# A change to a kernel

A Trainium2 kernel in Tile for eight cores. Each change is traced through the code before it is run; then its result is given, and at the end why.

## The reference

~~~python
import numpy as np
import jax
import jax.numpy as jnp
def _softmax(x, axis=-1):
    return jax.nn.softmax(x, axis=axis)
def _gelu(x):
    return jax.nn.gelu(x, approximate=True)
def _silu(x):
    return jax.nn.silu(x)
def _sigmoid(x):
    return jax.nn.sigmoid(x)
def _layernorm(x, axis=-1, eps=1e-05):
    m = jnp.mean(x, axis=axis, keepdims=True)
    v = jnp.var(x, axis=axis, keepdims=True)
    return (x - m) / jnp.sqrt(v + eps)
def _scatter_add(tgt, idx, src, axis=0):
    return tgt.at[idx].add(src)
def _segment_sum(src, seg, n):
    return jax.ops.segment_sum(src, seg, n)
kernel_name = 'mk_xattn_seq_d1_seqx_r8_24beea'
def setup_float32(seed: int=0):
    np.random.seed(seed)
    _w = jnp.asarray
    def _rec_inputs():
        import jax
        import jax.numpy as jnp
        _rk = jax.random.key(0)
        x = -0.000719 + 1.001 * jax.random.normal(jax.random.fold_in(_rk, 1), (4, 256, 160), jnp.float32)
        _lenS = 256 - jax.random.randint(jax.random.fold_in(_rk, 7), (4,), 0, max(1, 256 // 4) + 1, jnp.int32)
        _lenS2 = 1601 - jax.random.randint(jax.random.fold_in(_rk, 8), (4,), 0, max(1, 1601 // 4) + 1, jnp.int32)
        _ctx_2048P = jax.random.normal(jax.random.fold_in(_rk, 11), (4, 16, 256), jnp.float32)
        _ctx_2048c = jax.random.dirichlet(jax.random.fold_in(_rk, 511), 0.3 * jnp.ones((16,), jnp.float32), (4, 1601))
        _ctx_2048t = jnp.einsum('bsk,bkd->bsd', _ctx_2048c, _ctx_2048P)
        _ctx_2048t = _ctx_2048t * jax.lax.rsqrt(jnp.mean(jnp.square(_ctx_2048t)) + 1e-12) * 0.953939
        ctx_2048 = 0.00257118 + 0.99863 * (_ctx_2048t + 0.3 * jax.random.normal(jax.random.fold_in(_rk, 611), (4, 1601, 256), jnp.float32))
        fside_S_0 = jax.random.uniform(jax.random.fold_in(_rk, 12), (256,), jnp.float32, 0.0, 0.999706)
        return (x, ctx_2048, fside_S_0)
    x, ctx_2048, fside_S_0 = _rec_inputs()
    def _L0_xattn_setup():
        import jax, jax.numpy as jnp
        import numpy as np
        HEADS = 20
        NUM_TOKENS = 4
        IP_SCALE = 1.0
        SEM_SCALE = 0.5
        RESCALE = 1.0
        EPS = 1e-12
        def _l2norm(x, axis=-1):
            n = jnp.sqrt(jnp.sum(x * x, axis=axis, keepdims=True))
            return x / jnp.maximum(n, EPS)
        key = jax.random.key(0)
        ks = jax.random.split(key, 10)
        B, S, C = (2, 128, 160)
        T, E = (81, 256)
        inp = {'hidden_states': jax.random.normal(ks[0], (B, S, C), jnp.float32), 'encoder_hidden_states': jax.random.normal(ks[1], (B, T, E), jnp.float32), 'spatial_mask': jax.random.uniform(ks[2], (S,), jnp.float32), 'W_q': jax.random.normal(ks[3], (C, C), jnp.float32) * C ** (-0.5), 'W_k': jax.random.normal(ks[4], (E, C), jnp.float32) * E ** (-0.5), 'W_v': jax.random.normal(ks[5], (E, C), jnp.float32) * E ** (-0.5), 'W_k_ip': jax.random.normal(ks[6], (E, C), jnp.float32) * E ** (-0.5), 'W_v_ip': jax.random.normal(ks[7], (E, C), jnp.float32) * E ** (-0.5), 'W_out': jax.random.normal(ks[8], (C, C), jnp.float32) * C ** (-0.5), 'b_out': jnp.zeros((C,), jnp.float32)}
        return inp
    _L0_xattn_all = _L0_xattn_setup()
    _L0_xattn_in = {k: v for k, v in _L0_xattn_all.items() if k in ('W_q', 'W_k', 'W_v', 'W_k_ip', 'W_v_ip', 'W_out', 'b_out')}
    del _L0_xattn_all
    return {'x': x, 'ctx_2048': ctx_2048, 'fside_S_0': fside_S_0, 'L0_xattn_W_q': _L0_xattn_in['W_q'], 'L0_xattn_W_k': _L0_xattn_in['W_k'], 'L0_xattn_W_v': _L0_xattn_in['W_v'], 'L0_xattn_W_k_ip': _L0_xattn_in['W_k_ip'], 'L0_xattn_W_v_ip': _L0_xattn_in['W_v_ip'], 'L0_xattn_W_out': _L0_xattn_in['W_out'], 'L0_xattn_b_out': _L0_xattn_in['b_out']}
def reference_float32(x, ctx_2048, fside_S_0, L0_xattn_W_q, L0_xattn_W_k, L0_xattn_W_v, L0_xattn_W_k_ip, L0_xattn_W_v_ip, L0_xattn_W_out, L0_xattn_b_out):
    import jax
    import jax.numpy as jnp
    def _L0_xattn_ref(hidden_states, encoder_hidden_states, spatial_mask, W_q, W_k, W_v, W_k_ip, W_v_ip, W_out, b_out):
        import jax, jax.numpy as jnp
        import numpy as np
        HEADS = 20
        NUM_TOKENS = 4
        IP_SCALE = 1.0
        SEM_SCALE = 0.5
        RESCALE = 1.0
        EPS = 1e-12
        def _l2norm(x, axis=-1):
            n = jnp.sqrt(jnp.sum(x * x, axis=axis, keepdims=True))
            return x / jnp.maximum(n, EPS)
        B, S, C = hidden_states.shape
        H = HEADS
        Dh = C // H
        attn_scale = Dh ** (-0.5)
        residual = hidden_states
        text_ehs = encoder_hidden_states[:, :-NUM_TOKENS]
        ip_ehs = encoder_hidden_states[:, -NUM_TOKENS:]
        def heads(x):
            return x.reshape(B, -1, H, Dh).transpose(0, 2, 1, 3)
        q = heads(hidden_states @ W_q)
        k_t = heads(text_ehs @ W_k)
        v_t = heads(text_ehs @ W_v)
        scores_t = jnp.einsum('bhsd,bhtd->bhst', q, k_t) * attn_scale
        probs_t = jax.nn.softmax(scores_t, axis=-1)
        text_out = jnp.einsum('bhst,bhtd->bhsd', probs_t, v_t)
        text_out = text_out.transpose(0, 2, 1, 3).reshape(B, S, C)
        k_ip = heads(ip_ehs @ W_k_ip)
        v_ip = heads(ip_ehs @ W_v_ip)
        attn_scores = jnp.einsum('bhsd,bhnd->bhsn', q, k_ip) * attn_scale
        qsem = jnp.einsum('bhst,bte->bhse', probs_t, text_ehs)
        qsem = _l2norm(qsem)
        ip_n = _l2norm(ip_ehs)
        sem = jnp.einsum('bhse,bne->bhsn', qsem, ip_n)
        sem = jax.lax.stop_gradient(sem)
        fused = attn_scores + SEM_SCALE * sem
        probs_ip = jax.nn.softmax(fused, axis=-1)
        probs_ip = probs_ip * spatial_mask[None, None, :, None]
        ip_out = jnp.einsum('bhsn,bhnd->bhsd', probs_ip, v_ip)
        ip_out = ip_out.transpose(0, 2, 1, 3).reshape(B, S, C)
        out = text_out + IP_SCALE * ip_out
        out = out @ W_out + b_out
        out = out + residual
        return out / RESCALE
    x = _L0_xattn_ref(x, ctx_2048, fside_S_0, L0_xattn_W_q, L0_xattn_W_k, L0_xattn_W_v, L0_xattn_W_k_ip, L0_xattn_W_v_ip, L0_xattn_W_out, L0_xattn_b_out)
    return x
_drawn_inputs = setup_float32
def setup_float32(seed=0):
    import zlib
    import numpy as np
    out = dict(_drawn_inputs(seed))
    spreads = {'L0_xattn_b_out': (0.0, 0.1)}
    factors = {}
    for name, (base, spread) in spreads.items():
        noise = np.random.default_rng([zlib.crc32(name.encode()), seed]).standard_normal(out[name].shape)
        drawn = base * np.exp(spread * noise) if base else spread * noise
        out[name] = jnp.asarray(drawn.astype(out[name].dtype))
    for name, factor in factors.items():
        out[name] = (out[name] * factor).astype(out[name].dtype)
    return out
def setup_inputs():
    return {k: jnp.asarray(v).astype(jnp.bfloat16) for k, v in setup_float32(0).items()}
def reference(**inputs):
    out = reference_float32(**{k: v.astype(jnp.float32) for k, v in inputs.items()})
    return jax.tree.map(lambda v: v.astype(jnp.bfloat16), out)
~~~

## The kernel

This version passes the check below.

~~~python
import numpy as np
import concourse.bass as bass
import concourse.tile as tile
from concourse import mybir
from concourse.libnrt import PhysicalAddress, get_dma_mask_from_physical, logical_to_physical_core_id
BF = mybir.dt.bfloat16
F32 = mybir.dt.float32
AF = mybir.ActivationFunctionType
OP = mybir.AluOpType
AX = mybir.AxisListType
NG, NJ = 5, 3
NQ = 3
W = 280
UW = 269
SCALE = 8.0 ** -0.5
LN_SCALE = float(2.0 ** 20)
PRE = "ffff a f aa a f a f 22 f a f a 2 a aa 3 aa 3 22 a 2 a 2 3 a 33 3 2 3"
POST = ("3 2 3 2 3 2", "3 3")
LIMIT = 70.0
def input_shard_spec():
    b = ("core_a", "core_b")
    return {"x": (b, None, None), "ctx_2048": (b, None, None),
            "L0_xattn_W_q": (None, "hbm"), "L0_xattn_W_k": (None, "hbm"), "L0_xattn_W_v": (None, "hbm"),
            "L0_xattn_W_k_ip": (None, "hbm"), "L0_xattn_W_v_ip": (None, "hbm"), "L0_xattn_W_out": ("hbm", None)}
def kernel(tc, ins, outs):
    nc = tc.nc
    out = outs[0]
    x, ctx, fs = ins["x"], ins["ctx_2048"], ins["fside_S_0"]
    wq, wk, wv = ins["L0_xattn_W_q"], ins["L0_xattn_W_k"], ins["L0_xattn_W_v"]
    wki, wvi = ins["L0_xattn_W_k_ip"], ins["L0_xattn_W_v_ip"]
    wo, bo = ins["L0_xattn_W_out"], ins["L0_xattn_b_out"]
    from contextlib import ExitStack
    with ExitStack() as es:
        sb = es.enter_context(tc.tile_pool(name="sb", bufs=1))
        wk_pool = es.enter_context(tc.tile_pool(name="wkp", bufs=2))
        ps = es.enter_context(tc.tile_pool(name="ps", bufs=1, space=bass.MemoryType.PSUM))
        vcopy, acopy, pcopy = nc.vector.tensor_copy, nc.scalar.copy, nc.gpsimd.tensor_copy
        def bank(shape, dt=F32, name="bk", tag="ub"):
            return ps.tile(shape, dt, name=name, tag=tag, bufs=2)
        EC = [sb.tile([128, 12, W], BF, name=f"EC{c}") for c in range(2)]
        main = ctx[0, 0:1536, :].rearrange("(p c) e -> p c e", c=12)
        eye = sb.tile([128, 128], BF, name="eye")
        m16 = sb.tile([128, 4, 4], F32, name="m16")
        maskt = sb.tile([128, 4], F32, name="maskt")
        MK = sb.tile([128, 4, 128], BF, name="MK")
        xt = sb.tile([128, 2, 160], BF, name="xt")
        WQ = sb.tile([80, 176], BF, name="WQ")
        WK = sb.tile([128, 176], BF, name="WK")
        WVI = sb.tile([128, 2, 84], BF, name="WVI")
        WKI = sb.tile([128, 176], BF, name="WKI")
        WVP = sb.tile([128, 2, 80], BF, name="WVP")
        WOT = sb.tile([80, 160], BF, name="WOT")
        WW = sb.tile([121, 160], BF, name="WW")
        m80 = sb.tile([80, 10], F32, name="m80")
        eyeh = sb.tile([128, 128], BF, name="eyeh")
        fsb = sb.tile([128, 2], BF, name="fsb")
        tl = sb.tile([65, 256], BF, name="tl")
        ET5 = sb.tile([128, 5, W], BF, name="ET5")
        warm = sb.tile([128, 512], BF, name="warm")
        ones = sb.tile([128, 128], BF, name="ones")
        ET_ = mybir.EngineType
        order = es.enter_context(ExitStack())
        order.enter_context(tc.manual_schedule(engines={ET_.PE, ET_.Activation, ET_.DVE, ET_.Pool}))
        nc.scalar.preload_act_table_set("natural_log_exp_and_others")
        nc.vector.memset(warm[:], 0.0)
        nc.vector.memset(eye[:], 1.0)
        nc.vector.memset(m16[:], 1.0)
        nc.gpsimd.affine_select(eye[:], eye[:], [[-1, 128]], OP.is_equal, 0.0, base=0, channel_multiplier=1)
        nc.gpsimd.affine_select(m16[:], m16[:], [[-8, 4], [-32, 4]], OP.is_ge, 0.0, base=0, channel_multiplier=1)
        nc.gpsimd.affine_select(m16[:], m16[:], [[8, 4], [32, 4]], OP.is_ge, 0.0, base=7, channel_multiplier=-1)
        nc.vector.tensor_reduce(maskt[:], m16[:], AX.X, OP.add)
        vcopy(MK[:], maskt[:].unsqueeze(2).to_broadcast([128, 4, 128]))
        nc.sync.dma_start(out=xt[:], in_=x[0, :, :].rearrange("(i b k) c -> k i b c", b=2, k=2))
        nc.scalar.dma_start(out=EC[0][:, 0:4, 8:264], in_=main[:, 0:4, :])
        nc.gpsimd.dma_start(out=tl[:], in_=ctx[0, 1536:1601, :])
        nc.scalar.dma_start(out=WK[:, 0:160], in_=wk[:, :].rearrange("(p a) c -> p (a c)", a=2))
        nc.sync.dma_start(out=WQ[:, 0:160], in_=wq[:, :].rearrange("(p a) c -> p (a c)", a=2))
        nc.sync.dma_start(out=EC[0][:, 4:8, 8:264], in_=main[:, 4:8, :])
        nc.scalar.dma_start(out=WVI[:, :, 0:80], in_=wv[:, :].rearrange("(p a) c -> p a c", a=2))
        nc.sync.dma_start(out=EC[0][:, 8:12, 8:264], in_=main[:, 8:12, :])
        for j in range(2):
            nc.sync.dma_start(out=ET5[64 * j:64 * j + 64, :, 8:264],
                              in_=ctx[0, 1536:1600, :].unsqueeze(1).to_broadcast([64, 5, 256]))
        nc.sync.dma_start(out=EC[1][:, :, 8:264], in_=main[:, :, :])
        for k in range(2):
            nc.sync.dma_start(out=fsb[64 * k:64 * k + 64], in_=fs[:].rearrange("(i b k) -> k i b", b=2, k=2)[k])
        nc.sync.dma_start(out=WW[120:121, :], in_=bo[:].rearrange("(a c) -> a c", a=1))
        nc.sync.dma_start(out=WKI[:, 0:160], in_=wki[:, :].rearrange("(p a) c -> p (a c)", a=2))
        nc.sync.dma_start(out=WVP[:], in_=wvi[:, :].rearrange("(p a) c -> p a c", a=2))
        nc.sync.dma_start(out=WOT[:], in_=wo[:, :])
        nc.sync.dma_start(out=WW[40:120, :], in_=wo[:, :])
        nc.vector.memset(WQ[:, 160:176], 0.0)
        nc.vector.memset(WK[:, 160:176], 0.0)
        nc.gpsimd.memset(WKI[:, 160:176], 0.0)
        for c in range(2):
            nc.gpsimd.memset(EC[c][:, :, 264:265], 1.0)
        nc.gpsimd.memset(ET5[:, :, 264:265], 1.0)
        nc.gpsimd.memset(ones[:], 4.0)
        nc.gpsimd.memset(m80[:], 1.0)
        nc.gpsimd.affine_select(m80[:], m80[:], [[-8, 10]], OP.is_ge, 0.0, base=0, channel_multiplier=1)
        nc.gpsimd.affine_select(m80[:], m80[:], [[8, 10]], OP.is_ge, 0.0, base=7, channel_multiplier=-1)
        nc.gpsimd.tensor_scalar(eyeh[:], eye[:], 0.5, None, OP.mult)
        lnb = sb.tile([128, 2], F32, name="lnb")
        nc.gpsimd.memset(lnb[:, 0:1], 1e-30)
        nc.gpsimd.memset(lnb[:, 1:2], float(0.5 * np.log(LN_SCALE)))
        def rsqrt(ap):
            nc.scalar.activation(ap, ap, AF.Ln, scale=LN_SCALE, bias=lnb[:, 0:1])
            nc.scalar.activation(ap, ap, AF.Exp, scale=-0.5, bias=lnb[:, 1:2])
        wps = bank([128, 512], F32, "wps", "ua")
        def warmup(k, n):
            for _ in range(k):
                nc.tensor.matmul(wps[:, 0:n], warm[:, 0:128], warm[:, 0:n], start=True, stop=True)
        xT = sb.tile([80, 2, 256], BF, name="xT")
        QR = sb.tile([128, NQ, 256], BF, name="QR")
        QB = [sb.tile([128, 4, 128], BF, name=f"QB_{g}") for g in range(NG)]
        ETs = [sb.tile([128, 2, 4, 128], BF, name=f"ET_{s}") for s in range(NJ)]
        KG = sb.tile([128, NQ, NJ, 128], BF, name="KG")
        VT = sb.tile([128, 12, 84], BF, name="VT")
        def qquads(lo, hi, q_ps, copy=vcopy):
            for q in range(lo, hi):
                for a in range(2):
                    for r in range(4):
                        nc.tensor.matmul(q_ps[32 * r:32 * r + 32, q - lo, :], WQ[:, 80 * a + 32 * q:80 * a + 32 * q + 32],
                                         xT[:, a, :], start=(a == 0), stop=(a == 1), tile_position=(0, 32 * r),
                                         skip_group_check=True)
            return lambda: copy(QR[:, lo:hi, :], q_ps)
        def qmask(g):
            q, m = g // 2, 2 * (g % 2)
            for j in range(2):
                nc.vector.tensor_scalar(QB[g][:].rearrange("p (b j) s -> p b j s", b=2)[:, :, j],
                                        QR[:, q, :].rearrange("p (b s) -> p b s", b=2), maskt[:, m + j:m + j + 1], None, OP.mult)
        def transposes(s, tps, engs, halves=(0, 1)):
            for eh in halves:
                for c in range(4):
                    nc.tensor.transpose(tps[eh][:, c, :], EC[0][:, 4 * s + c, 8:264].rearrange("p (e a) -> p a e", a=2)[:, eh, :], eye[:])
            for eh in halves:
                if engs[eh]:
                    engs[eh](ETs[s][:, eh], tps[eh])
        def kproj(s, q0, q1, copy, tag):
            kp = bank([128, q1 - q0, 128], F32, "kp", tag)
            for q in range(q0, q1):
                for eh in range(2):
                    for r in range(4):
                        nc.tensor.matmul(kp[32 * r:32 * r + 32, q - q0, :], WK[:, 80 * eh + 32 * q:80 * eh + 32 * q + 32],
                                         ETs[s][:, eh, r, :], start=(eh == 0), stop=(eh == 1),
                                         tile_position=(0, 32 * r), skip_group_check=True)
            return lambda: copy(KG[:, q0:q1, s, :], kp[:])
        def slots(e, c0, c1):
            ap = EC[e][:, c0:c1, :]
            return bass.AP(tensor=ap.tensor, offset=ap.offset, ap=[ap.ap[0], [W, c1 - c0], [UW, 2], [1, 8]])
        def vproj(c0, tag):
            vp = bank([128, 2, 84], F32, "vp", tag)
            for i in range(2):
                c = c0 + i
                for eh in range(2):
                    nc.tensor.matmul(vp[:, i, :], ETs[c // 4][:, eh, c % 4, :], WVI[:, eh, :],
                                     start=(eh == 0), stop=(eh == 1))
            def evac():
                vcopy(VT[:, c0:c0 + 2, :], vp[:])
                fill_v(0, c0, c0 + 2)
                fill_ip(0, c0, c0 + 2)
            return evac
        def fill_v(g, c0=0, c1=12):
            pcopy(slots(g % 2, c0, c1), VT[:, c0:c1, 16 * g:16 * g + 16].rearrange("p c (k d) -> p c k d", k=2))
        def fill_ip(c, c0=0, c1=12):
            pcopy(EC[c][:, c0:c1, 265:269], VT[:, c0:c1, 80:84])
        PT, PTT, UB = {}, {}, {}
        def scores(g, s):
            sc = ps.tile([128, 4, 512], F32, name="sc", tag="sc", bufs=1)
            for r in range(4):
                nc.tensor.matmul(sc[:, r, :], KG[32 * r:32 * r + 32, g // 2, s, :],
                                 QB[g][32 * r:32 * r + 32].rearrange("p h s -> p (h s)"),
                                 start=True, stop=True, tile_position=(32 * r, 0))
            pt = wk_pool.tile([128, 4, 4, 128], BF, name="pt", tag="pt", bufs=7)
            nc.scalar.activation(pt[:].rearrange("p r h s -> p r (h s)"), sc[:], AF.Exp, scale=SCALE)
            PT[g, s] = pt
        def ubank(g, j):
            if (g, j) in UB:
                return UB[g, j], False
            UB[g, j] = bank([128, 512], F32, f"ub{j}", "ua" if j < 2 else "ub")
            return UB[g, j], True
        def umain(g, s, heads, stop=False):
            for j in heads:
                ub, first = ubank(g, j)
                e = EC[g % 2]
                o = 0 if j % 2 == 0 else 8
                for c in range(4):
                    nc.tensor.matmul(ub[:, 0:UW], PT[g, s][:, c, j, :], e[:, 4 * s + c, o:o + UW],
                                     start=(first and c == 0), stop=(stop and c == 3))
        def utail(g, heads, stops=()):
            first = {u: ubank(g, u)[1] for u in heads}
            for u in heads:
                j, bk = u % 2, u // 2
                nc.tensor.matmul(UB[g, u][:, 0:UW], PTT["t"][64 * j:64 * j + 61, g, 128 * bk:128 * bk + 128],
                                 ET5[64 * j:64 * j + 61, g, 8 * j:8 * j + UW],
                                 start=first[u], stop=u in stops, tile_position=(64 * j, 0))
        warmup(5, 512)
        xT_ps = bank([80, 2, 2, 128], BF, "xT_ps", "ua")
        for a in range(2):
            for bk in range(2):
                nc.tensor.transpose(xT_ps[:, a, bk, :], xt[:, bk, :].rearrange("p (c a) -> p a c", a=2)[:, a, :], eye[:])
        acopy(xT[:].rearrange("p a (b s) -> p a b s", b=2), xT_ps[:])
        tp0 = [bank([128, 4, 128], BF, "tp0")[:] for _ in range(2)]
        transposes(0, tp0, (vcopy, vcopy))
        qquads(0, 1, bank([128, 1, 256], F32, "q0", "ua")[:], acopy)()
        kproj(0, 0, 1, acopy, "ub")()
        qmask(0)
        tt = bank([128, 2, 66], BF, "tt", "ua")
        for eh in range(2):
            nc.tensor.transpose(tt[:, eh, 0:65], tl[:].rearrange("p (e a) -> p a e", a=2)[:, eh, :], eye[0:65, 0:65])
        ETT = sb.tile([128, 2, 65], BF, name="ETT")
        acopy(ETT[:], tt[:, :, 0:65])
        acopy(WVI[:, :, 80:84], ETT[:, :, 61:65])
        tp1 = bank([128, 2, 4, 128], BF, "tp1")
        transposes(1, [tp1[:, 0], tp1[:, 1]], (vcopy, vcopy))
        qquads(1, 2, bank([128, 1, 256], F32, "q1", "ua")[:], acopy)()
        scores(0, 0)
        ev = vproj(0, "ua"), vproj(2, "ua")
        ev[0]()
        kproj(1, 0, 1, vcopy, "ub")()
        ev[1]()
        tp2 = bank([128, 2, 4, 128], BF, "tp2")
        transposes(2, [tp2[:, 0], tp2[:, 1]], (vcopy, vcopy))
        qquads(2, 3, bank([128, 1, 256], F32, "q2")[:], acopy)()
        vproj(4, "ua")()
        vproj(6, "ua")()
        scores(0, 1)
        kproj(2, 0, 1, vcopy, "ub")()
        vproj(8, "ub")()
        qmask(1)
        umain(0, 0, (0, 1))
        def tails():
            sc = ps.tile([128, 4, 512], F32, name="sc", tag="sc", bufs=1)
            for g in range(NG):
                r, m = g % 4, 2 * (g % 2)
                nc.tensor.matmul(sc[:, r, 256 * (g // 4):256 * (g // 4) + 256],
                                 KTB[32 * r:32 * r + 32, g // 2, m:m + 2].rearrange("p j t -> p (j t)"),
                                 QR[32 * r:32 * r + 32, g // 2, :],
                                 start=True, stop=True, tile_position=(32 * r, 0))
            ptt = sb.tile([128, NG, 256], BF, name="ptt")
            nc.scalar.activation(ptt[:, 0:4], sc[:, :, 0:256], AF.Exp, scale=SCALE)
            nc.scalar.activation(ptt[:, 4], sc[:, 0, 256:512], AF.Exp, scale=SCALE)
            PTT["t"] = ptt
        KTS = sb.tile([128, NQ, 64], BF, name="KTS")
        KTB = sb.tile([128, NQ, 4, 64], BF, name="KTB")
        VTT = sb.tile([128, 80], BF, name="VTT")
        kt_ps = bank([128, NQ, 64], F32, "kt_ps")
        for q in range(NQ):
            for eh in range(2):
                for r in range(4):
                    nc.tensor.matmul(kt_ps[32 * r:32 * r + 32, q, :], WK[:, 80 * eh + 32 * q:80 * eh + 32 * q + 32],
                                     ETT[:, eh, 0:64], start=(eh == 0), stop=(eh == 1),
                                     tile_position=(0, 32 * r), skip_group_check=True)
        vcopy(KTS[:], kt_ps[:])
        nc.vector.tensor_tensor(KTB[:], KTS[:].unsqueeze(2).to_broadcast([128, NQ, 4, 64]),
                                MK[:, :, 0:64].unsqueeze(1).to_broadcast([128, NQ, 4, 64]), OP.mult)
        vproj(10, "ub")()
        scores(0, 2)
        umain(0, 1, (0, 1))
        fill_ip(1)
        fill_v(1)
        vt_ps = bank([128, 84], F32, "vt_ps")
        for eh in range(2):
            for k in range(2):
                nc.tensor.matmul(vt_ps[64 * k:64 * k + 64, :], ETT[:, eh, 0:64], WVI[:, eh, :],
                                 start=(eh == 0), stop=(eh == 1), tile_position=(0, 64 * k), skip_group_check=True)
        vcopy(VTT[:], vt_ps[:, 0:80])
        vcopy(ET5[:, :, 265:269], vt_ps[:, 80:84].unsqueeze(1).to_broadcast([128, 5, 4]))
        for j in range(2):
            pcopy(ET5[:, :, 269 * j:269 * j + 8], VTT[:].rearrange("p (g q) -> p g q", g=5)[:, :, 8 * j:8 * j + 8])
        kproj(0, 1, 3, vcopy, "ub")()
        kproj(1, 1, 3, vcopy, "ub")()
        tails()
        umain(0, 2, (0, 1))
        kproj(2, 1, 3, vcopy, "ub")()
        KB = sb.tile([32, NQ, 4, 4], BF, name="KB")
        VB = sb.tile([80, 10, 4], BF, name="VB")
        SIP = sb.tile([128, 2, 12, 4], F32, name="SIP")
        ETB = sb.tile([128, 128], BF, name="ETB")
        half = sb.tile([128, 2], F32, name="half")
        Y = sb.tile([128, 2, 121], BF, name="Y")
        ipn = sb.tile([128, 4], F32, name="ipn")
        ipm = sb.tile([128, 4], F32, name="ipm")
        SIN = sb.tile([128, 2, 2, 4], F32, name="SIN")
        sq = sb.tile([128, 2, 4], BF, name="sq")
        nc.gpsimd.memset(Y[:, :, 120:121], 0.5)
        nc.gpsimd.tensor_tensor(sq[:], ETT[:, :, 61:65], ETT[:, :, 61:65], OP.mult)
        fsf = sb.tile([128, 2], F32, name="fsf")
        ipb = []
        def ip_setup1():
            b = bank([128, 512], F32, "ips")
            ipb.append(b)
            ki = b[0:32, 0:12].rearrange("p (u n) -> p u n", n=4)
            for q in range(NQ):
                for eh in range(2):
                    nc.tensor.matmul(ki[:, q, :], WKI[:, 80 * eh + 32 * q:80 * eh + 32 * q + 32], ETT[:, eh, 61:65],
                                     start=(eh == 0), stop=(eh == 1), skip_group_check=True)
            for eh in range(2):
                nc.tensor.matmul(b[0:80, 16:20], WVP[:, eh, :], ETT[:, eh, 61:65],
                                 start=(eh == 0), stop=(eh == 1), skip_group_check=True)
            for eh in range(2):
                nc.tensor.matmul(b[:, 48:52], ones[:], sq[:, eh, :], start=(eh == 0), stop=(eh == 1),
                                 skip_group_check=True)
            nc.vector.tensor_tensor(KB[:], ki.unsqueeze(2).to_broadcast([32, NQ, 4, 4]),
                                    maskt[0:32].unsqueeze(1).unsqueeze(3).to_broadcast([32, NQ, 4, 4]), OP.mult)
            nc.vector.tensor_tensor(VB[:], b[0:80, 16:20].unsqueeze(1).to_broadcast([80, 10, 4]),
                                    m80[:].unsqueeze(2).to_broadcast([80, 10, 4]), OP.mult)
            nc.vector.tensor_scalar(ipn[:], b[:, 48:52], 4e-24, None, OP.max)
            vcopy(fsf[:], fsb[:])
        def ip_setup2():
            (b,) = ipb
            sip = b[:, 64:160]
            for bk in range(2):
                for q in range(NQ):
                    nc.tensor.matmul(sip[:, 48 * bk + 16 * q:48 * bk + 16 * q + 16], QR[0:32, q, 128 * bk:128 * bk + 128],
                                     KB[:, q].rearrange("p j n -> p (j n)"), start=True, stop=True, skip_group_check=True)
            nc.vector.tensor_scalar(SIP[:].rearrange("p b h n -> p (b h n)"), sip, SCALE, None, OP.mult)
        def vo_setup():
            b = bank([128, 512], F32, "vo")
            nc.tensor.matmul(b[0:40, 0:160], VB[:].rearrange("p h n -> p (h n)"), WOT[:], start=True, stop=True)
            vcopy(WW[0:40, :], b[0:40, 0:160])
        kmx = sb.tile([128, NQ], F32, name="kmx")
        ktm = sb.tile([128, NQ], F32, name="ktm")
        qmx = sb.tile([128, NQ], F32, name="qmx")
        zz = sb.tile([128, NQ, 16], BF, name="zz")
        flag = sb.tile([1, 1], mybir.dt.int32, name="flag")
        def kbound(q):
            nc.vector.tensor_reduce(kmx[:, q:q + 1], KG[:, q].rearrange("p s t -> p (s t)"), AX.X, OP.max,
                                    apply_absolute_value=True)
        def qbound():
            nc.vector.tensor_reduce(ktm[:], KTS[:], AX.X, OP.max, apply_absolute_value=True)
            nc.vector.tensor_reduce(qmx[:], QR[:], AX.X, OP.max, apply_absolute_value=True)
        def bound():
            nc.vector.tensor_tensor(kmx[:], kmx[:], ktm[:], OP.max)
            nc.vector.tensor_tensor(kmx[:], kmx[:], qmx[:], OP.mult)
            nc.vector.tensor_tensor(zz[:], kmx[:].unsqueeze(2).to_broadcast([128, NQ, 16]),
                                    m16[:].rearrange("p j r -> p (j r)").unsqueeze(1).to_broadcast([128, NQ, 16]), OP.mult)
        def bound2():
            bd = bank([1, 40], F32, "bd", "ub")
            nc.tensor.matmul(bd[:], ones[:, 0:1], zz[:].rearrange("p q n -> p (q n)")[:, 0:40], start=True, stop=True)
            bm = sb.tile([1, 1], F32, name="bm")
            nc.vector.tensor_reduce(bm[:], bd[:], AX.X, OP.max)
            nc.vector.tensor_scalar(flag[:], bm[:], 4.0 * LIMIT / SCALE, None, OP.is_gt)
        US = {}
        def ucopy(g, pr):
            if pr == 0:
                US[g] = wk_pool.tile([128, 2, 1064], F32, name="us", tag="us", bufs=2)
            for j in (2 * pr, 2 * pr + 1):
                b = (j % 2) * UW
                vcopy(US[g][:, pr, b:b + UW], UB[g, j][:, 0:UW])
        def phase(*gens):
            gens = list(gens)
            while gens:
                for z in list(gens):
                    if next(z, 1):
                        gens.remove(z)
        def finalize(g, split=False):
            us = US[g]
            mid = us[:, :, 264:264 + 522].rearrange("p a (b k) -> p a b k", k=261)
            zv = mid[:, :, :, 0]
            ipv = mid[:, :, :, 1:5]
            vv = us[:, :, 0:1060].rearrange("p a (b k) -> p a b k", k=530)[:, :, :, 0:8]
            rz = wk_pool.tile([128, 2, 2], F32, name="rz", tag="rz")
            nsq = wk_pool.tile([128, 2, 2], F32, name="nsq", tag="nsq")
            f = wk_pool.tile([128, 2, 2], F32, name="f", tag="f")
            fu = wk_pool.tile([128, 4, 4], F32, name="fu", tag="fu")
            mx = wk_pool.tile([128, 4], F32, name="mx", tag="mx")
            zi = wk_pool.tile([128, 4], F32, name="zi", tag="zi")
            f4 = fu[:].rearrange("p (a b) n -> p a b n", a=2)
            z4 = zi[:].rearrange("p (a b) -> p a b", a=2)
            if not split:
                nc.vector.reciprocal(rz[:], zv)
                yield 0
            for u in range(4):
                a, b = u // 2, u % 2
                if split and b == 0:
                    nc.vector.reciprocal(rz[:, a], zv[:, a])
                    yield 0
                junk = wk_pool.tile([128, 256], BF, name="junk", tag="junk", bufs=4)
                e0 = 8 if b == 0 else UW
                ev = us[:, a, e0:e0 + 256]
                if split and u == 2:
                    nc.scalar.activation(junk[:], ev, AF.Square, scale=rz[:, a, b:b + 1], accum_out=f[:, a, b:b + 1])
                else:
                    nc.vector.scalar_tensor_tensor(junk[:], ev, rz[:, a, b:b + 1], ev, OP.mult, OP.mult,
                                                   accum_out=nsq[:, a, b:b + 1])
                    yield int(split and u == 1)
            for lo, hi in ((0, 2), (3, 4)) if split else ((0, 4),):
                fl, nl, rl = (t[:].rearrange("p a b -> p (a b)")[:, lo:hi] for t in (f, nsq, rz))
                nc.vector.tensor_tensor(fl, nl, rl, OP.mult)
                yield 0
            nc.vector.tensor_tensor(Y[:, :, 40 + 16 * g:56 + 16 * g].rearrange("p a (b d) -> p a b d", b=2), vv,
                                    rz[:].unsqueeze(3).to_broadcast([128, 2, 2, 8]), OP.mult)
            yield 0
            nc.vector.tensor_tensor(f4, ipv, ipn[:].unsqueeze(1).unsqueeze(1).to_broadcast([128, 2, 2, 4]), OP.mult)
            yield 1
            rsqrt(f[:])
            nc.vector.scalar_tensor_tensor(f[:], f[:], 1e12, rz[:], OP.min, OP.mult)
            yield 0
            nc.vector.tensor_tensor(f4, f4, f[:].unsqueeze(3).to_broadcast([128, 2, 2, 4]), OP.mult)
            yield 0
            nc.vector.tensor_tensor(f4, f4, SIP[:, :, 2 * g:2 * g + 2], OP.add)
            yield 0
            nc.vector.tensor_reduce(mx[:], fu[:], AX.X, OP.max)
            yield 0
            nc.vector.tensor_tensor(fu[:], fu[:], mx[:].unsqueeze(2).to_broadcast([128, 4, 4]), OP.subtract)
            if split:
                nc.scalar.activation(fu[:], fu[:], AF.Exp)
            yield 1
            if not split:
                nc.scalar.activation(fu[:], fu[:], AF.Exp)
            nc.vector.tensor_reduce(zi[:], fu[:], AX.X, OP.add)
            yield 0
            nc.vector.reciprocal(zi[:], zi[:])
            yield 0
            nc.vector.tensor_tensor(z4, z4, fsf[:].unsqueeze(2).to_broadcast([128, 2, 2]), OP.mult)
            yield 0
            nc.vector.tensor_tensor(Y[:, :, 8 * g:8 * g + 8].rearrange("p a (b n) -> p a b n", b=2), f4,
                                    z4.unsqueeze(3).to_broadcast([128, 2, 2, 4]), OP.mult)
            yield 1
        def small():
            return [wk_pool.tile([128, n], F32, name=nm, tag=nm, bufs=5) for nm, n in (("st", 8), ("wl", 4), ("ful", 4))]
        def finalize_last(g, u, tiles, ub, vs, zc, squares):
            st, w, fu = tiles
            bk, h = u // 2, 2 * g + u % 2
            nsq, rz, nm, zi, nsa, lb = (st[:, i:i + 1] for i in range(6))
            nc.vector.reciprocal(rz, ub[:, zc:zc + 1])
            yield 0
            def square(src, acc):
                junk = wk_pool.tile([128, 256], BF, name="junkl", tag="junkl", bufs=2)
                nc.scalar.activation(junk[:, 0:src.shape[-1]], src, AF.Square, scale=rz, accum_out=acc)
            if len(squares) > 1:
                square(squares[0], nsa)
            else:
                square(squares[0], nsq)
                yield 0
                nc.gpsimd.tensor_tensor(nsq, nsq, half[:, 0:1], OP.pow)
            yield 0
            nc.vector.scalar_tensor_tensor(w[:], ub[:, zc + 1:zc + 5], rz, ipm[:], OP.mult, OP.mult)
            yield 0
            nc.vector.tensor_scalar(Y[:, bk, 40 + 8 * h:48 + 8 * h], vs, rz, None, OP.mult)
            yield 0
            if len(squares) > 1:
                nc.vector.tensor_scalar(lb, nsa, LN_SCALE, 1e-30, OP.mult, OP.add)
                yield 0
                square(squares[1], nsq)
                yield 0
                nc.scalar.activation(nsq, nsq, AF.Ln, scale=LN_SCALE, bias=lb)
                nc.scalar.activation(nsq, nsq, AF.Exp, scale=-0.5, bias=lnb[:, 1:2])
                yield 0
            nc.vector.scalar_tensor_tensor(w[:], nsq.to_broadcast([128, 4]), 1e12, w[:], OP.min, OP.mult)
            yield 0
            nc.vector.tensor_tensor_reduce(fu[:], w[:], SIN[:, bk, u % 2, :], 1.0, 3e38, OP.add, OP.min, nm)
            yield 0
            if len(squares) > 1:
                nc.scalar.activation(fu[:], fu[:], AF.Exp, scale=-1.0, bias=nm, accum_out=zi)
            else:
                nc.scalar.activation(fu[:], fu[:], AF.Exp, scale=-1.0, bias=nm)
                yield 0
                nc.vector.tensor_reduce(zi, fu[:], AX.X, OP.add)
            yield 0
            nc.vector.reciprocal(zi, zi)
            yield 0
            nc.vector.scalar_tensor_tensor(Y[:, bk, 4 * h:4 * h + 4], fu[:], zi, fsf[:, bk:bk + 1].to_broadcast([128, 4]),
                                           OP.mult, OP.mult)
            yield 0
        def finalize_pair(g):
            rz, nsq, nm, zi = (wk_pool.tile([128, 2], F32, name=nm, tag=nm) for nm in ("prz", "pnq", "pnm", "pzi"))
            w = wk_pool.tile([128, 2, 4], F32, name="pw", tag="pw")
            fu = wk_pool.tile([128, 2, 4], F32, name="pfu", tag="pfu")
            b24 = [128, 2, 4]
            for u, (e0, zc) in enumerate(((8, 264), (0, 256))):
                junk = wk_pool.tile([128, 256], BF, name="junkl", tag="junkl", bufs=2)
                nc.vector.reciprocal(rz[:, u:u + 1], UB[g, u][:, zc:zc + 1])
                nc.scalar.activation(junk[:], UB[g, u][:, e0:e0 + 256], AF.Square, scale=rz[:, u:u + 1],
                                     accum_out=nsq[:, u:u + 1])
                yield 0
            nc.gpsimd.tensor_tensor(nsq[:], nsq[:], half[:], OP.pow)
            yield 0
            for u, zc in enumerate((264, 256)):
                nc.vector.scalar_tensor_tensor(w[:, u], UB[g, u][:, zc + 1:zc + 5], rz[:, u:u + 1], ipm[:], OP.mult, OP.mult)
                yield 0
            for u, vc in enumerate((0, 261)):
                h = 2 * g + u
                nc.vector.tensor_scalar(Y[:, 0, 40 + 8 * h:48 + 8 * h], UB[g, u][:, vc:vc + 8], rz[:, u:u + 1], None, OP.mult)
                yield 0
                if u == 0:
                    nc.vector.scalar_tensor_tensor(w[:], nsq[:].unsqueeze(2).to_broadcast(b24), 1e12, w[:], OP.min, OP.mult)
                    yield 0
            for u in range(2):
                nc.vector.tensor_tensor_reduce(fu[:, u], w[:, u], SIN[:, 0, u, :], 1.0, 3e38, OP.add, OP.min, nm[:, u:u + 1])
                yield 0
            nc.vector.tensor_tensor(fu[:], fu[:], nm[:].unsqueeze(2).to_broadcast(b24), OP.subtract)
            yield 0
            nc.scalar.activation(fu[:], fu[:], AF.Exp, scale=-1.0)
            yield 0
            nc.vector.tensor_reduce(zi[:], fu[:], AX.X, OP.add)
            yield 0
            nc.vector.reciprocal(zi[:], zi[:])
            yield 0
            nc.vector.scalar_tensor_tensor(Y[:, 0, 8 * g:8 * g + 8].rearrange("p (u n) -> p u n", n=4), fu[:], fsf[:, 0:1],
                                           zi[:].unsqueeze(2).to_broadcast(b24), OP.mult, OP.mult)
            yield 0
        A, B = (0, 1), (2, 3)
        every = [sb.tile([128, 2, 2, 320], BF, name=f"every{b}") for b in range(2)]
        total = [sb.tile([128, 2, 320], BF, name=f"total{b}") for b in range(2)]
        mine = [sb.tile([64, 2, 160], BF, name=f"mine{b}") for b in range(2)]
        umain(0, 0, B)
        scores(1, 0)
        utail(0, A, A)
        ucopy(0, 0)
        kbound(0)
        kbound(1)
        umain(0, 1, B)
        umain(0, 2, (2,))
        scores(1, 1)
        umain(0, 2, (3,))
        qmask(2)
        utail(0, B, B)
        ucopy(0, 1)
        fill_v(2)
        place = {1: {"0A1": (1, 2), "0B1": (2, 0), "2A0": (2, 1)},
                 2: {"0A0": (2, 2), "0B0": (3, 0), "1B1": (3, 1), "2B1": (3, 2)},
                 3: {"1A1": (4, 0), "1B0": (4, 1), "2B0": (4, 2)}}
        fz = None
        for g in range(1, NG - 1):
            def block(j, units, stop=False):
                for u in units:
                    umain(g, j, (u,), stop)
                    at = place[g].get(f"{j}{'AABB'[u]}{u % 2}")
                    if at:
                        scores(*at)
            block(0, A)
            if g == 1:
                ip_setup1()
            if g == 2:
                vo_setup()
                bound2()
            if g == 1:
                rsqrt(ipn[:])
            if g > 1:
                phase(fz)
            block(1, A)
            if g == 1:
                ip_setup2()
            before, fz = fz, finalize(g - 1)
            phase(fz)
            if g + 2 < NG:
                qmask(g + 2)
            if g == 1:
                kbound(2)
                qbound()
                bound()
            if g == 2:
                nc.gpsimd.tensor_scalar(ipm[:], ipn[:], -1.0, None, OP.mult)
                nc.gpsimd.tensor_scalar(SIN[:], SIP[:, :, 8:10], -1.0, None, OP.mult)
                nc.gpsimd.memset(ETB[:], 0.0)
                nc.gpsimd.memset(half[:], -0.5)
                pcopy(ETB[64:125, :], ET5[64:125, 0, 8:136])
                for e in every:
                    nc.gpsimd.memset(e[:], 0.0)
            block(0, B)
            if g > 1:
                phase(before)
            utail(g, A + B)
            block(1, B)
            block(2, A, True)
            ucopy(g, 0)
            if g == NG - 2:
                new = finalize(g, True)
                phase(fz, new)
            block(2, B, True)
            ucopy(g, 1)
            if g + 2 < NG:
                fill_v(g + 2)
            else:
                old, fz = fz, new
        g = NG - 1
        tiles = {u: small() for u in (2, 3)}
        umain(g, 0, A)
        umain(g, 1, A)
        utail(g, A + (2,))
        u3, _ = ubank(g, 3)
        nc.tensor.matmul(u3[:, 0:141], PTT["t"][64:125, g, 128:256], ET5[64:125, g, 136:277], start=True, stop=False,
                         tile_position=(64, 0))
        umain(g, 2, A, True)
        for s in range(NJ):
            umain(g, s, (2,), s == 2)
        for c in range(12):
            nc.tensor.matmul(u3[:, 0:141], PT[g, c // 4][:, c % 4, 3, :], EC[0][:, c, 136:277], start=False, stop=(c == 11))
        u3b = bank([128, 128], F32, "u3b", "ua")
        for c in range(12):
            nc.tensor.matmul(u3b[:], PT[g, c // 4][:, c % 4, 3, :], EC[0][:, c, 8:136], start=(c == 0), stop=False)
        nc.tensor.matmul(u3b[:], PTT["t"][:, g, 128:256], ETB[:], start=False, stop=True)
        u2 = UB[g, 2]
        gens = dict(f=fz, a=finalize_pair(g),
                    **{"2": finalize_last(g, 2, tiles[2], u2, u2[:, 0:8], 264, (u2[:, 8:264],)),
                       "3": finalize_last(g, 3, tiles[3], u3, u3[:, 133:141], 128, (u3[:, 0:128], u3b[:]))})
        def steps(seq):
            for ch in seq.replace(" ", ""):
                next(gens[ch])
        phase(fz, old)
        steps(PRE)
        yT = sb.tile([121, 2, 128], BF, name="yT")
        yT0 = bank([121, 128], BF, "yt0", "ua")
        def turn0():
            nc.tensor.transpose(yT0[:], Y[:, 0, :], eye[:])
            acopy(yT[:, 0, :], yT0[:])
        turn0()
        big = nc.values_load(flag[0:1, 0:1], min_val=0, max_val=1)
        with tc.If(big > 0, preferred_fallthrough_block=True):
            KGF = sb.tile([128, 20, 448], BF, name="KGF")
            QBF = sb.tile([128, 20, 128], BF, name="QBF")
            VTF = sb.tile([128, 13, 2, 80], BF, name="VTF")
            qi = sb.tile([128, 128], BF, name="qi")
            ki = sb.tile([128, 448], BF, name="ki")
            P = sb.tile([128, 4, 384], BF, name="P")
            Pt = sb.tile([128, 64], BF, name="Pt")
            PF = sb.tile([128, 13, 128], BF, name="PF")
            rzf = sb.tile([128, 20], F32, name="rzf")
            nf = sb.tile([128, 20], F32, name="nf")
            mf = sb.tile([128, 20], F32, name="mf")
            wf = sb.tile([128, 20, 4], F32, name="wf")
            vf = sb.tile([128, 20, 8], F32, name="vf")
            kf = KGF[:].rearrange("p (b h) t -> p b h t", b=2)
            for q in range(NQ):
                n = min(4, 10 - 4 * q)
                for out_, in_ in ((kf[:, :, 4 * q:4 * q + n, 0:384], KG[:, q].rearrange("p s t -> p (s t)")),
                                  (kf[:, :, 4 * q:4 * q + n, 384:448], KTS[:, q, :])):
                    vcopy(out_, in_.unsqueeze(1).unsqueeze(1).to_broadcast([128, 2, n, in_.shape[-1]]))
            for g in range(NG):
                vcopy(QBF[:].rearrange("p (b h) t -> p b h t", b=2)[:, :, 2 * g:2 * g + 2],
                      QB[g][:].rearrange("p (b j) t -> p b j t", b=2))
            vcopy(VTF[:, 0:12], VT[:, :, 0:80].unsqueeze(2).to_broadcast([128, 12, 2, 80]))
            vcopy(VTF[:, 12], VTT[:].unsqueeze(1).to_broadcast([128, 2, 80]))
            nc.vector.memset(Pt[:], 0.0)
            with tc.For_i(0, 20, 1) as i:
                vcopy(qi[:], QBF[:].rearrange("p i t -> p (i t)")[:, bass.ds(i * 128, 128)])
                vcopy(ki[:], KGF[:].rearrange("p i t -> p (i t)")[:, bass.ds(i * 448, 448)])
                vcopy(EC[0][:, :, 0:8], VTF[:, 0:12].rearrange("p c b o -> p c (b o)")[:, :, bass.ds(i * 8, 8)])
                vcopy(ET5[:, 0, 0:8], VTF[:, 12].rearrange("p b o -> p (b o)")[:, bass.ds(i * 8, 8)])
                sc = ps.tile([128, 4, 512], F32, name="scf", tag="sc", bufs=1)
                for r in range(4):
                    nc.tensor.matmul(sc[:, r, 0:445], qi[32 * r:32 * r + 32], ki[32 * r:32 * r + 32, 0:445],
                                     start=True, stop=True, tile_position=(32 * r, 0))
                nm = wk_pool.tile([128, 1], F32, name="nmf", tag="nmf")
                nc.vector.tensor_reduce(nm[:], sc[:, :, 0:445], AX.XY, OP.max, negate=True)
                nc.vector.tensor_scalar(nm[:], nm[:], SCALE, None, OP.mult)
                nc.scalar.activation(P[:], sc[:, :, 0:384], AF.Exp, scale=SCALE, bias=nm[:])
                nc.scalar.activation(Pt[:, 0:61], sc[:, 0, 384:445], AF.Exp, scale=SCALE, bias=nm[:])
                pp = ps.tile([128, 4, 1024], BF, name="pp", tag="sc", bufs=1)
                for c in range(12):
                    nc.tensor.transpose(pp[:, c // 4, 128 * (c % 4):128 * (c % 4) + 128],
                                        P[:, c % 4, 128 * (c // 4):128 * (c // 4) + 128], eye[:])
                nc.tensor.transpose(pp[0:64, 3, 0:128], Pt[:], eye[:])
                acopy(PF[:, 0:12, :].rearrange("p (b c) s -> p b (c s)", b=3), pp[:, 0:3, 0:512])
                acopy(PF[0:64, 12, :], pp[0:64, 3, 0:128])
                ue = bank([128, 512], F32, "ue", "ub")
                for c in range(13):
                    n = 128 if c < 12 else 61
                    nc.tensor.matmul(ue[:, 0:UW], PF[0:n, c, :], EC[0][:, c, 0:UW] if c < 12 else ET5[0:n, 0, 0:UW],
                                     start=(c == 0), stop=(c == 12))
                rz = wk_pool.tile([128, 1], F32, name="rzi", tag="rzi")
                nq = wk_pool.tile([128, 1], F32, name="nqi", tag="nqi")
                junk = wk_pool.tile([128, 256], BF, name="junkl", tag="junkl", bufs=2)
                nc.vector.reciprocal(rz[:], ue[:, 264:265])
                nc.scalar.activation(junk[:], ue[:, 8:264], AF.Square, scale=rz[:], accum_out=nq[:])
                vcopy(rzf[:, bass.ds(i, 1)], rz[:])
                vcopy(nf[:, bass.ds(i, 1)], nq[:])
                nc.vector.scalar_tensor_tensor(wf[:].rearrange("p i n -> p (i n)")[:, bass.ds(i * 4, 4)], ue[:, 265:269],
                                               rz[:], ipn[:], OP.mult, OP.mult)
                nc.vector.tensor_scalar(vf[:].rearrange("p i d -> p (i d)")[:, bass.ds(i * 8, 8)], ue[:, 0:8],
                                        rz[:], None, OP.mult)
            rsqrt(nf[:])
            nc.vector.tensor_scalar(nf[:], nf[:], 1e12, None, OP.min)
            vcopy(tiles[2][2][:], wf[:, 18])
            vcopy(tiles[3][0][:, 0:1], nf[:, 19:20])
            nc.vector.tensor_scalar(tiles[3][1][:], wf[:, 19], -1.0, None, OP.mult)
            b20 = [128, 20, 4]
            nc.vector.tensor_tensor(wf[:], wf[:], nf[:].unsqueeze(2).to_broadcast(b20), OP.mult)
            nc.vector.tensor_tensor(wf[:].rearrange("p (b h) n -> p b h n", b=2), wf[:].rearrange("p (b h) n -> p b h n", b=2),
                                    SIP[:, :, 0:10], OP.add)
            nc.vector.tensor_reduce(mf[:], wf[:], AX.X, OP.max)
            nc.vector.tensor_tensor(wf[:], wf[:], mf[:].unsqueeze(2).to_broadcast(b20), OP.subtract)
            nc.scalar.activation(wf[:], wf[:], AF.Exp)
            nc.vector.tensor_reduce(mf[:], wf[:], AX.X, OP.add)
            nc.vector.reciprocal(mf[:], mf[:])
            for bk in range(2):
                h = slice(10 * bk, 10 * bk + 10)
                nc.vector.tensor_scalar(mf[:, h], mf[:, h], fsf[:, bk:bk + 1], None, OP.mult)
                nc.vector.tensor_tensor(Y[:, bk, 0:40].rearrange("p (h n) -> p h n", n=4), wf[:, h],
                                        mf[:, h].unsqueeze(2).to_broadcast([128, 10, 4]), OP.mult)
                vcopy(Y[:, bk, 40:120].rearrange("p (h d) -> p h d", d=8), vf[:, h])
            turn0()
        fin = ps.tile([128, 4, 512], F32, name="fin", tag="sc", bufs=1)
        yT1 = bank([121, 128], BF, "yt1", "ub")
        o0 = fin[0:64, 0:2, 0:160]
        o1 = [bank([64, 160], F32, f"o1{k}", t)[:] for k, t in enumerate(("ua", "ub"))]
        o = [[o0[:, k, :] for k in range(2)], o1]
        def base(bk):
            for k in range(2):
                nc.tensor.matmul(o[bk][k], eyeh[:, 64 * k:64 * k + 64], xt[:, bk, :], start=True, stop=False)
        def project(bk):
            for k in range(2):
                nc.tensor.matmul(o[bk][k], yT[:, bk, 64 * k:64 * k + 64], WW[:], start=False, stop=True)
        base(0)
        base(1)
        project(0)
        steps(POST[0])
        acopy(mine[0][:], o0)
        steps(POST[1])
        nc.tensor.transpose(yT1[:], Y[:, 1, :], eye[:])
        vcopy(yT[:, 1, :], yT1[:])
        project(1)
        for k in range(2):
            (vcopy, acopy)[k](mine[1][:, k, :], o1[k])
        with tc.collective(replica_groups=[list(range(8))], shared_outs=[e[:] for e in every], sems=2) as cc:
            for bk in range(2):
                for arm in tc.SwitchCoreId([ET_.Pool]):
                    def core(r):
                        return logical_to_physical_core_id(arm.logical - arm.logical % 8 + r, arm.node_id_4, trn_type="TRN2")
                    rank, root = arm.logical % 8, core(0)
                    pa = PhysicalAddress.from_phys(root, node_id=arm.node_id_4)
                    p0 = 64 * (rank // 2 % 2)
                    cc.remote_dma(every[bk][p0:p0 + 64, rank // 4, rank % 2, :], mine[bk][:].rearrange("p k o -> p (k o)"),
                                  remote_sem=cc.sems[bk], pid=pa.pnc, routing_id=pa.rid,
                                  dma_engine_mask=get_dma_mask_from_physical(arm.pa.phys, root))
                    if rank == 0:
                        cc.wait_inc(cc.sems[bk], sum(bin(get_dma_mask_from_physical(core(r), root)).count("1")
                                                     for r in range(8)), acquire=[every[bk][:]])
        for bk in range(2):
            for hb in range(2):
                nc.vector.tensor_tensor(total[bk][:, hb, :], every[bk][:, hb, 0, :], every[bk][:, hb, 1, :], OP.add)
                (nc.sync, nc.scalar)[hb].dma_start(
                    out=out[2 * hb:2 * hb + 2, :, :].rearrange("b (i t k) o -> t (b i) (k o)", t=2, k=2)[bk],
                    in_=total[bk][:, hb, :])
        order.close()
~~~

## The check

Each version is built for the chip and then run in the instruction-level simulator with its race detector on. The run must end, and the outputs must be finite and agree with the reference within bounds. A version can fail by a data race, a semaphore race, a deadlock, NaN or inf, wrong values, a read of memory that it has not written, or a refusal by the build. The simulator fills memory that was never written with NaN and refuses most reads of bytes that still belong to an earlier tile. Tile gives a tile its slot at its first write; tiles of one tag take their slots in the order in which the code first writes them, while other ready work may be reordered; a deadlock over slots is found when the kernel is built.

## Change 1, to the kernel above

~~~diff
--- before.py
+++ after.py
@@ -14,7 +14,7 @@
 UW = 269
 SCALE = 8.0 ** -0.5
 LN_SCALE = float(2.0 ** 20)
-PRE = "ffff a f aa a f a f 22 f a f a 2 a aa 3 aa 3 22 a 2 a 2 3 a 33 3 2 3"
+PRE = "ffff a f aa a f a f 22 f a f a 2 a aa 3 aa 3 22 a 2 a 2 3 a 33 33 2 3"
 POST = ("3 2 3 2 3 2", "3 3")
 LIMIT = 70.0
 def input_shard_spec():
@@ -431,6 +431,8 @@
                 nc.scalar.activation(junk[:, 0:src.shape[-1]], src, AF.Square, scale=rz, accum_out=acc)
             if len(squares) > 1:
                 square(squares[0], nsa)
+                yield 0
+                nc.vector.tensor_scalar(lb, nsa, LN_SCALE, 1e-30, OP.mult, OP.add)
             else:
                 square(squares[0], nsq)
                 yield 0
@@ -441,11 +443,10 @@
             nc.vector.tensor_scalar(Y[:, bk, 40 + 8 * h:48 + 8 * h], vs, rz, None, OP.mult)
             yield 0
             if len(squares) > 1:
-                nc.vector.tensor_scalar(lb, nsa, LN_SCALE, 1e-30, OP.mult, OP.add)
-                yield 0
                 square(squares[1], nsq)
                 yield 0
                 nc.scalar.activation(nsq, nsq, AF.Ln, scale=LN_SCALE, bias=lb)
+                yield 0
                 nc.scalar.activation(nsq, nsq, AF.Exp, scale=-0.5, bias=lnb[:, 1:2])
                 yield 0
             nc.vector.scalar_tensor_tensor(w[:], nsq.to_broadcast([128, 4]), 1e12, w[:], OP.min, OP.mult)
@@ -673,7 +674,6 @@
                                         rz[:], None, OP.mult)
             rsqrt(nf[:])
             nc.vector.tensor_scalar(nf[:], nf[:], 1e12, None, OP.min)
-            vcopy(tiles[2][2][:], wf[:, 18])
             vcopy(tiles[3][0][:, 0:1], nf[:, 19:20])
             nc.vector.tensor_scalar(tiles[3][1][:], wf[:, 19], -1.0, None, OP.mult)
             b20 = [128, 20, 4]
@@ -683,6 +683,7 @@
             nc.vector.tensor_reduce(mf[:], wf[:], AX.X, OP.max)
             nc.vector.tensor_tensor(wf[:], wf[:], mf[:].unsqueeze(2).to_broadcast(b20), OP.subtract)
             nc.scalar.activation(wf[:], wf[:], AF.Exp)
+            vcopy(tiles[2][2][:], wf[:, 18])
             nc.vector.tensor_reduce(mf[:], wf[:], AX.X, OP.add)
             nc.vector.reciprocal(mf[:], mf[:])
             for bk in range(2):
~~~

### Trace

1. The diff, in order.
- `PRE`: one `3` is added, so "33 3 2 3" becomes "33 33 2 3".
- `finalize_last`, two-square branch: `lb` moves to directly after `square(squares[0], nsa)`, with a yield between. It touches `st` columns 4 and 5.
- Same function: the old `lb` line and its yield go, and a yield appears between Ln and Exp on `nsq` (`st` column 0).
- Fallback: `vcopy(tiles[2][2][:], wf[:, 18])` moves from after the clamp of `nf` to after `nc.scalar.activation(wf[:], wf[:], AF.Exp)`.
- No pool tag, shape, semaphore or bank is added.

2. Does the step string still match generator "3"? Old segments: reciprocal 1, square0 2, w 3, Y 4, lb 5, square1 6, Ln+Exp 7, min 8, reduce 9, exp 10, reciprocal 11, Y 12. Old PRE has 3s as 1, 1, 1, 2, 1, 1 = 7; POST adds 3 and 2, making 12. New segments: reciprocal 1, square0 2, lb 3, w 4, Y 5, square1 6, Ln 7, Exp 8, min 9, reduce 10, exp 11, reciprocal 12, Y 13. New PRE gives 1+1+1+2+2+1 = 8, and 8+5 = 13. Every segment runs, and no `next` runs past the last yield, so no StopIteration arises.

3. Is generator "2" disturbed by the edit in the shared function? Its branch is the `else`: reciprocal 1, square 2, pow 3, w 4, Y 5, min 6, reduce 7, Exp 8, sum 9, reciprocal 10, Y 11. PRE has 2+1+2+1+1+1 = 8 and POST 3. That is 11, unchanged. The new yield sits inside the `if` arm.

4. Where does the split between PRE and POST now fall? After PRE, "3" has finished Exp on `nsq`, the same state as before. POST begins with `w = min(nsq, 1e12) * w`. The last transpose of `Y[:, 1, :]` follows `steps(POST[1])`, whose second 3 is segment 13, the write of Y columns 4h.. for h=9. Both Y writes precede the transpose.

5. Could `lb` read `nsa` too early, or could Ln read `lb` before it is written? `nsa` is the `accum_out` of square0 in segment 2; `lb` on VectorE is segment 3; `bias=lb` is segment 7. Each producer is traced before its consumer, and these are tile accesses, so the semaphores are generated. `lb` is `st[:, 5:6]` and nothing else writes column 5. The unpacking of six columns stays within `n=8`.

6. What enters between Ln and Exp? The string places "33 33 2 3": segments 4,5 then 6,7, then generator 2's Exp on its own `fu`, then segment 8. Generator 2's `tiles[2]` and generator 3's `tiles[3]` are separate slots (bufs=5, two calls of `small()`). Ln and Exp both belong to the preloaded `natural_log_exp_and_others`; the Trainium skill (ScalarE: Activation LUTs) puts both functions in that set, so no wrong table is met. `nsq` of generator 3 is untouched between.

7. PSUM: square0 (ScalarE) and `w` and `vs` (VectorE) read `u3`; square1 reads `u3b`. The relative order of these three on `u3` remains ACT, then DVE, DVE, and two engines on one bank are serialised for a tensor. square1 is segment 6, still in PRE, before `yT0 = bank(..., "ua")` is first written, so the "ua" rotation sees the same last readers. `junkl` is first written in the order pair, pair, "2", "3", "3", as before. No slot cycle can arise, since all waits point back in code order.

8. Fallback: which form must `tiles[2][2]` hold? After the `If`, generator 2 runs segments 9 to 11: sum of `fu`, reciprocal, and `fu*zi*fsf` into Y. So `fu` must be already exponentiated. The new copy comes after the subtraction of `mf` and the Exp. Index 18 = 10*bk + h with bk=1, h=8, which is right. The old position stored the unnormalised `wf`, wrong for this split; the change repairs the branch. Since the former version passes, the branch is presumably not taken with these inputs, or its error was tolerated; either way the new value is right.

9. Are the other handovers consistent? `tiles[3][0][:, 0:1]` receives clamped `nf[:, 19:20]` as `nsq`, and `tiles[3][1]` receives `-wf[:, 19]` before `wf` is multiplied by `nf`. Segment 9 then multiplies them. This suits a split after the Exp, which step 4 confirmed. The moved copy reads `wf` after an ACT write and before VectorE's later reads; `wf` is not overwritten afterwards.

10. Weighing: all counts close and no buffer gains a new lifetime. The riskiest access is Ln's `bias=lb`, closed by segment 3 preceding segment 7. The numbers computed on the normal path are identical. The forecast is a pass.

Verdict before the run: it passes the check (chance of passing: 95 in 100).

### Result

The version passed the check.

## Why change 1 passed

A near version produced NaN or inf:

~~~text
concourse.bass_interp.WorkerFailure: Worker process crashed during simulation: 1 (exit code 1), 2 (exit code 1), 3 (exit code 1), 4 (exit code 1), 5 (exit code 1), 6 (exit code 1), 7 (exit code 1), 8 (exit code 1)
Worker 1 raised bass_rust.NonfiniteError: yt0_1118 has 1024 nan elements, 6.6115702479338845%
(The other workers' errors are in this exception's `raised`, and on stderr.)
~~~

From that version to this one:

~~~diff
--- before.py
+++ after.py
@@ -15,5 +15,5 @@
 SCALE = 8.0 ** -0.5
 LN_SCALE = float(2.0 ** 20)
-PRE = "ffff a f aa f a f 22 f a f a 2 a aa 3 aa 3 22 a 2 a 2 3 a 33 33 2 3"
+PRE = "ffff a f aa a f a f 22 f a f a 2 a aa 3 aa 3 22 a 2 a 2 3 a 33 33 2 3"
 POST = ("3 2 3 2 3 2", "3 3")
 LIMIT = 70.0
~~~

The schedule in `PRE` is positional: `steps` runs one `next` per letter, so each generator must reach its last write before the transpose that reads `Y`.

- **Generator "3"** has 13 segments after the edit. `PRE` gives 8 and `POST` 5. The added `3` pays for the new yield between Ln and Exp; the yield that went with the old `lb` line returns behind `square(squares[0], nsa)`.
- **Generator "a"** (`finalize_pair`) has 15 segments. `PRE` holds 15 `a`, and `POST` holds none. Its fifteenth writes `Y[:, 0, 8 * g:8 * g + 8]`, columns 32 to 39 at g = 4, just before `turn0()` transposes `Y[:, 0, :]`.

The near version has "a f aa f a" where this one has "a f aa a f a", so only 14 `a`. That final write never runs. Eight columns of `Y` become eight rows of `yT0`: 8 × 128 = 1024 NaN of 121 × 128 = 15488 elements, 6.61 %, the message's count exactly. Unwritten memory is NaN by the check's rule.

The rule, that every segment before a consumer needs its letter, comes from the code. The message confirms it.

On a chip. No chip run of this version is shown, and a pass in the simulator leaves that open.

The trace in hindsight. The forecast was right. Step 2 decided it for "3" (8 + 5 = 13) and step 3 for "2" (8 + 3 = 11); both recount correctly. The trace never counted `a` (15) or `f` (9), so step 10's "all counts close" covers only two of four generators. Both uncounted ones do close, but the near version failed on `a`. One reason in step 7 is false: not all waits point back in code order. At g = 4 the two `ua` slots hold `UB[g, 0]` and `UB[g, 1]`, so the first write of `u3b`, the third `ua` tile, must wait for reads of `UB[g, 0]` that `finalize_pair` issues later in the code. No cycle arises because those reads need only matmuls issued before `u3b`, and in `PRE` all of the `a` segments come before the `3` segment whose square reads `u3b`. Step 8 leaves the untaken fallback to a guess ("presumably not taken"). Its reading of the code holds: generator "2" has passed its Exp before the `If`, so the copy of `wf[:, 18]` belongs after the Exp, and the earlier kernel had it wrong there. The pass leaves whether the branch was taken, and so its values, unsettled; a run with the branch known taken: not run.

To carry over. When a change edits yields or a step string that drives several generators, count the letters against the segments for every generator, and check that each one's last write comes before the transpose or other read that uses it.
